# A change to a kernel

A Trainium2 kernel in Tile. Each change is traced through the code before it is run; then its result is given, and at the end why.

## The inputs

From the reference program:

~~~python
kernel_name = 'mk_sandwich_d1_jaxref_r4_4a7449'
_drawn_inputs = setup_inputs
def setup_inputs(seed: int=0):
    np.random.seed(seed)
    _w = jnp.asarray
    def _L0_attn_setup():
        import jax, jax.numpy as jnp
        import numpy as np
        import math
        HIDDEN = 512
        NUM_HEADS = 16
        HEAD_SIZE = HIDDEN // NUM_HEADS
        BATCH = 2
        SEQ = 512
        key = jax.random.key(seed)
        k_x, k_wq, k_bq, k_wo, k_bo = jax.random.split(key, 5)
        scale_in = 1.0 / math.sqrt(HIDDEN)
        return {'x': jax.random.normal(k_x, (BATCH, SEQ, HIDDEN), dtype=jnp.float32), 'Wqkv': jax.random.normal(k_wq, (HIDDEN, 3 * HIDDEN), dtype=jnp.float32) * scale_in, 'bqkv': jax.random.normal(k_bq, (3 * HIDDEN,), dtype=jnp.float32) * 0.01, 'Wo': jax.random.normal(k_wo, (HIDDEN, HIDDEN), dtype=jnp.float32) * scale_in, 'bo': jax.random.normal(k_bo, (HIDDEN,), dtype=jnp.float32) * 0.01}
    _L0_attn_in = _L0_attn_setup()
    def _L0_ffn_setup():
        import jax, jax.numpy as jnp
        import numpy as np
        ZERO_POINT = 128.0
        def _dequant(wq, scale):
            return (wq.astype(jnp.float32) - ZERO_POINT) * scale[:, None]
        key = jax.random.key(seed)
        ks = jax.random.split(key, 7)
        H, I = (512, 2048)
        B, S = (2, 512)
        hidden_state = jax.random.normal(ks[0], (B, S, H), dtype=jnp.float32)
        gate_w = jax.random.randint(ks[1], (I, H), 0, 64, dtype=jnp.int32)
        up_w = jax.random.randint(ks[2], (I, H), 0, 64, dtype=jnp.int32)
        down_w = jax.random.randint(ks[3], (H, I), 0, 64, dtype=jnp.int32)
        gate_scale = jax.random.uniform(ks[4], (I,), dtype=jnp.float32) * 0.02
        up_scale = jax.random.uniform(ks[5], (I,), dtype=jnp.float32) * 0.02
        down_scale = jax.random.uniform(ks[6], (H,), dtype=jnp.float32) * 0.02
        return {'hidden_state': hidden_state, 'gate_w': gate_w, 'gate_scale': gate_scale, 'up_w': up_w, 'up_scale': up_scale, 'down_w': down_w, 'down_scale': down_scale}
    _L0_ffn_in = _L0_ffn_setup()
    _d = {'L0_attn_x': _L0_attn_in['x'], 'L0_attn_Wqkv': _L0_attn_in['Wqkv'], 'L0_attn_bqkv': _L0_attn_in['bqkv'], 'L0_attn_Wo': _L0_attn_in['Wo'], 'L0_attn_bo': _L0_attn_in['bo'], 'L0_ffn_gate_w': _L0_ffn_in['gate_w'], 'L0_ffn_gate_scale': _L0_ffn_in['gate_scale'], 'L0_ffn_up_w': _L0_ffn_in['up_w'], 'L0_ffn_up_scale': _L0_ffn_in['up_scale'], 'L0_ffn_down_w': _L0_ffn_in['down_w'], 'L0_ffn_down_scale': _L0_ffn_in['down_scale']}
    _x0 = _d['L0_attn_x']
    _d['L0_attn_x'] = jax.random.normal(jax.random.fold_in(jax.random.key(seed), 1), (4, 1024, 512), dtype=_x0.dtype)
    del _x0
    return _d
def setup_inputs(seed=0):
    import zlib
    import numpy as np
    out = dict(_drawn_inputs(seed))
    spreads = {}
    factors = {}
    for name, (base, spread) in spreads.items():
        noise = np.random.default_rng([zlib.crc32(name.encode()), seed]).standard_normal(out[name].shape)
        drawn = base * np.exp(spread * noise) if base else spread * noise
        out[name] = jnp.asarray(drawn.astype(out[name].dtype))
    for name, factor in factors.items():
        out[name] = (out[name] * factor).astype(out[name].dtype)
    return out
~~~

## The kernel

This version passes the check below. Parts that the changes do not touch are left out, as marked.

~~~python
import math
from contextlib import ExitStack
import concourse.bass as bass
import concourse.tile as tile
from concourse import mybir
from concourse.bass import ts
from concourse.masks import make_identity
from concourse._compat import with_exitstack
F32 = mybir.dt.float32
# ... lines 10 to 16 stand in the diff
P = 128
MASKED = -10000.0
ZERO_POINT = 128.0
EPS = 1e-5
EXACT = 4096.0 - ZERO_POINT
@with_exitstack
def tile_attn_ffn_sandwich(
    ctx: ExitStack,
    tc: tile.TileContext,
    x: bass.AP,
    wqkv: bass.AP,
    bqk: bass.AP,
    bv: bass.AP,
    wo: bass.AP,
    bo: bass.AP,
    gate_wt: bass.AP,
    gate_s: bass.AP,
    up_wt: bass.AP,
    up_s: bass.AP,
    down_wt: bass.AP,
    down_s: bass.AP,
    out: bass.AP,
):
    nc = tc.nc
    B, S, H = x.shape
    I = gate_wt.shape[1]
    HC = H // P
    D = 32
    HPB = P // D
    NJ = S // P
    NT = B * NJ
    IC = I // P
    GT = 4
    RSQ = 1.0 / math.sqrt(D)
    keep = ctx.enter_context(tc.tile_pool(name="keep", bufs=1))
    dram = ctx.enter_context(
        tc.tile_pool(name="between", bufs=1, space=bass.MemoryType.DRAM)
    )
# ... lines 55 to 69 stand in the diff
        for i, t in enumerate(tiles):
# ... lines 71 to 78 stand in the diff
            dst, src, mv[:, i, 0:1], mv[:, i, 1:2], ALU.subtract, ALU.mult
        )
    with ExitStack() as actx:
# ... lines 82 to 136 stand in the diff
            cpool.tile([P, 4, HPB], F32, tag=f"least{g}", name=f"least{g}")
            for g in range(S // 512)
        ]
        for g, t in enumerate(least):
            nc.gpsimd.memset(t, -MASKED)
        nc.gpsimd.affine_select(
            out=least[-1], in_=least[-1], compare_op=ALU.is_gt, fill=3.0e38,
            base=4 * P - 1, pattern=[[-P, 4], [0, HPB]], channel_multiplier=-1,
        )
        wide = [
            cpool.tile([P, 4, HPB, D], BF16, tag=f"wide{k}", name=f"wide{k}")
            for k in range(2)
# ... lines 149 to 323 stand in the diff
            nc.vector.tensor_tensor(m, m, least[g], ALU.min)
            w = wide[g % 2]
            nc.vector.tensor_copy(w[:, :, :, 0], m)
# ... lines 327 to 498 stand in the diff
        nc.tensor.transpose(pf[:1, :], most, ident)
        top = p4.tile([1, 1], F32, tag="top", name="top")
        nc.vector.tensor_reduce(top, pf[:1, :], AX.X, ALU.max)
        fits = keep.tile([1, 1], I32, tag="fits", name="fits")
        nc.vector.tensor_scalar(fits, top, EXACT, None, ALU.is_le)
    IB = 256
    def ffn(exact):
        MM = F32R if exact else F32
        with ExitStack() as fctx:
            def pool(name, bufs, **kw):
                return fctx.enter_context(
                    tc.tile_pool(name=name, bufs=bufs, reuse_waits="tile", **kw)
                )
            wpool = pool("f_w", 1)
            spool = pool("f_stage", 2)
            p1 = pool("f_1", 1)
            p2 = pool("f_2", 2)
            p4 = pool("f_4", 4)
            ps_acc = pool("f_acc", 1, space=bass.MemoryType.PSUM)
            ps_gu = pool("f_gu", 4, space=bass.MemoryType.PSUM)
            gs_sb = wpool.tile([P, IC], F32, tag="gs", name="gs_sb")
            us_sb = wpool.tile([P, IC], F32, tag="us", name="us_sb")
            ds_sb = wpool.tile([P, H], F32, tag="ds", name="ds_sb")
            nc.sync.dma_start(gs_sb, gate_s)
            nc.sync.dma_start(us_sb, up_s)
            nc.sync.dma_start(ds_sb, down_s.to_broadcast((P, H)))
            gw, uw, dw = [], [], []
            def load_block(blocks, what, src, shape):
                k = len(blocks)
                raw = spool.tile(shape, I32, tag="raw", name=f"raw_{what}{k}")
                nc.sync.dma_start(raw, src)
                w = wpool.tile(shape, MM, tag=f"{what}{k}", name=f"{what}{k}")
                nc.vector.tensor_scalar_add(w, raw, -ZERO_POINT)
# ... lines 532 to 535 left out
            for k in range(I // IB):
                load_block(gw, "g", gsrc[:, :, ts(k, IB)], [P, HC, IB])
                load_block(uw, "u", usrc[:, :, ts(k, IB)], [P, HC, IB])
                load_block(dw, "d", dsrc[:, ts(k, IB // P), :], [P, IB // P, H])
            held = {}
            def rows_of(t0):
                if t0 not in held:
                    b, j = divmod(t0, NJ)
                    t = p2.tile([P, GT, H], F32, tag="x2", name=f"x2_{t0}")
                    nc.sync.dma_start(
                        t, x2[b, j * P : (j + GT) * P, :].rearrange("(i p) h -> p i h", p=P)
# ... lines 547 to 549 left out
            def layernorm_ffn(t0):
                xnT = [
                    p1.tile([P, HC, GT * P], MM, tag=f"xnT2{k}", name=f"xnT2{k}_{t0}")
                    for k in range(1 + exact)
                ]
                rows = rows_of(t0)
                mv = mean_rstd(p4, rows, f"f{t0}")
                for i, row in enumerate(rows):
                    xn = p2.tile([P, H], F32, tag="xn2", name=f"xn2_{t0 + i}")
                    normalized(xn, row, mv, i)
                    pt = ps_gu.tile([P, HC, P], F32, tag="gu", name=f"xt2_{t0 + i}")
                    for c in range(HC):
                        nc.tensor.transpose(pt[:, c, :], xn[:, ts(c, P)], ident)
                    if exact:
                        nc.scalar.copy(xnT[0][:, :, ts(i, P)], pt)
                        nc.vector.tensor_tensor(
# ... lines 566 to 572 stand in the diff
                acc = [
                    ps_acc.tile([P, H], F32, tag=f"acc{i}", name=f"acc_{t0}_{i}")
                    for i in range(GT)
                ]
                def down(i, h):
                    for t in range(GT):
                        for k, part in enumerate(h):
                            nc.tensor.matmul(
                                acc[t],
                                lhsT=part[:, ts(t, P)],
                                rhs=dw[i * P // IB][:, i % (IB // P), :],
                                start=(i == 0 and k == 0),
                                stop=(i == IC - 1 and k == len(h) - 1),
                            )
                prev = None
                for i in range(IC):
                    pg = ps_gu.tile([P, 512], F32, tag="gu", name=f"pg_{t0}_{i}")
                    pu = ps_gu.tile([P, 512], F32, tag="gu", name=f"pu_{t0}_{i}")
                    for dst, w in ((pg, gw), (pu, uw)):
                        for c in range(HC):
                            for k, part in enumerate(xnT):
                                nc.tensor.matmul(
                                    dst,
                                    lhsT=w[i * P // IB][:, c, ts(i % (IB // P), P)],
                                    rhs=part[:, c, :],
                                    start=(c == 0 and k == 0),
                                    stop=(c == HC - 1 and k == len(xnT) - 1),
                                )
                    s = p2.tile([P, 512], F32, tag="s", name=f"s_{t0}_{i}")
                    nc.scalar.activation(s, pg, AF.Silu, scale=gs_sb[:, i : i + 1])
                    h = p2.tile([P, 512], F32, tag="h", name=f"h_{t0}_{i}")
# ... lines 604 to 606 left out
                    parts = [h]
                    if exact:
                        parts = [
                            p2.tile([P, 512], F32R, tag=f"h{k}", name=f"h{k}_{t0}_{i}")
# ... lines 611 to 616 left out
                    prev = parts
                nxt = layernorm_ffn(t0 + GT) if t0 + GT < NT else None
# ... lines 619 to 622 left out
                mv = mean_rstd(p4, [y[:, i, :] for i in range(GT)], f"y{t0}")
# ... lines 624 to 630 left out
                xnT = nxt
# ... lines 632 to 636 left out
def kernel(**inputs):
# ... lines 638 to 642 left out
    H = x.shape[2]
# ... lines 644 to 661 left out
    arrays, args = {}, []
    for name, v in given.items():
        v = np.ascontiguousarray(v)
        arrays[f"in_{name}"] = v
        args.append(
            nc.dram_tensor(f"in_{name}", v.shape, mybir.dt.from_np(v.dtype), kind="ExternalInput").ap()
        )
    args.append(nc.dram_tensor("out_0", x.shape, F32, kind="ExternalOutput").ap())
# ... lines 670 to 673 left out
~~~

## The check

Each version is built for the chip and then run in the instruction-level simulator with its race detector on. The run must end, and the outputs must be finite and agree with the reference within bounds. A version can fail by a data race, a semaphore race, a deadlock, NaN or inf, wrong values, a read of memory that it has not written, or a refusal by the build. The simulator fills memory that was never written with NaN and refuses most reads of bytes that still belong to an earlier tile. Tile gives a tile its slot at its first write; tiles of one tag take their slots in the order in which the code first writes them, while other ready work may be reordered; a deadlock over slots is found when the kernel is built.

## Change 1, to the kernel above

~~~diff
--- before.py
+++ after.py
@@ -10,7 +10,6 @@
 F32R = mybir.dt.float32r
 BF16 = mybir.dt.bfloat16
 I32 = mybir.dt.int32
-U32 = mybir.dt.uint32
 AF = mybir.ActivationFunctionType
 ALU = mybir.AluOpType
 AX = mybir.AxisListType
@@ -55,15 +54,8 @@
     x2 = dram.tile([B, S, H], F32, tag="x2", name="x2")
     ident = keep.tile([P, P], F32, tag="ident", name="ident")
     make_identity(nc, ident)
-    eps = keep.tile([P, 1], F32, tag="eps", name="eps")
-    nc.vector.memset(eps, EPS)
-    turn = [0]
-    def evacuate(dst, src):
-        turn[0] += 1
-        if turn[0] % 2:
-            nc.scalar.copy(dst, src)
-        else:
-            nc.vector.tensor_copy(dst, src)
+    minus_half = keep.tile([P, 1], F32, tag="minus_half", name="minus_half")
+    nc.gpsimd.memset(minus_half, -0.5)
     def mean_rstd(pool, tiles, name):
         n = len(tiles)
         mv = pool.tile([P, n, 2], F32, tag="mv", name=f"mv_{name}")
@@ -71,8 +63,11 @@
             st = pool.tile([P, 6], F32, tag="st", name=f"st_{name}_{i}")
             nc.vector.bn_stats(st, t)
             nc.vector.bn_aggr(mv[:, i, :], st)
-        nc.scalar.activation(mv[:, :, 1], mv[:, :, 1], AF.Sqrt, bias=eps)
-        nc.vector.reciprocal(mv[:, :, 1], mv[:, :, 1])
+        rs = pool.tile([P, n], F32, tag="rs", name=f"rs_{name}")
+        nc.gpsimd.tensor_scalar_add(rs, mv[:, :, 1], EPS)
+        nc.gpsimd.tensor_tensor(
+            mv[:, :, 1], rs, minus_half.to_broadcast((P, n)), ALU.pow
+        )
         return mv
     def normalized(dst, src, mv, i):
         nc.vector.tensor_scalar(
@@ -82,55 +77,72 @@
         cpool = actx.enter_context(tc.tile_pool(name="a_w", bufs=1))
         p1 = actx.enter_context(tc.tile_pool(name="a_1", bufs=1))
         p2 = actx.enter_context(tc.tile_pool(name="a_2", bufs=2))
+        p3 = actx.enter_context(tc.tile_pool(name="a_3", bufs=3))
         p4 = actx.enter_context(tc.tile_pool(name="a_4", bufs=4))
-        ppt = actx.enter_context(tc.tile_pool(name="a_pt", bufs=6))
+        ppt = actx.enter_context(tc.tile_pool(name="a_pt", bufs=5))
+        ps_st = actx.enter_context(
+            tc.tile_pool(name="a_st", bufs=1, space=bass.MemoryType.PSUM)
+        )
         ps_big = actx.enter_context(
-            tc.tile_pool(name="a_big", bufs=3, space=bass.MemoryType.PSUM)
+            tc.tile_pool(name="a_big", bufs=2, space=bass.MemoryType.PSUM)
         )
         ps_acc = actx.enter_context(
             tc.tile_pool(name="a_acc", bufs=1, space=bass.MemoryType.PSUM)
         )
-        wqkv_sb = cpool.tile([P, HC, 3 * H], F32, tag="wqkv", name="wqkv_sb")
+        wsrc = wqkv.rearrange("(c p) n -> p c n", p=P)
+        wqk = {}
+        def load_wqk(hb):
+            for which in range(2):
+                t = cpool.tile([P, HC, P], F32, tag=f"w{which}{hb}", name=f"w{which}{hb}")
+                o = which * H + hb * P
+                nc.scalar.dma_start(t, wsrc[:, :, o : o + P])
+                wqk[which, hb] = t
+        wv_sb = cpool.tile([P, HC, H], F32, tag="wv", name="wv_sb")
         wo_sb = cpool.tile([P, HC, H], F32, tag="wo", name="wo_sb")
         bqk_sb = cpool.tile([P, 2 * HC], F32, tag="bqk", name="bqk_sb")
         bv_sb = cpool.tile([P, H], F32, tag="bv", name="bv_sb")
         bo_sb = cpool.tile([P, H], F32, tag="bo", name="bo_sb")
-        wsrc = wqkv.rearrange("(c p) n -> p c n", p=P)
-        for part in (2, 0, 1):
-            nc.scalar.dma_start(
-                wqkv_sb[:, :, ts(part, H)], wsrc[:, :, ts(part, H)]
-            )
         nc.scalar.dma_start(bqk_sb, bqk)
+        load_wqk(0)
+        nc.scalar.dma_start(wv_sb, wsrc[:, :, 2 * H :])
         nc.scalar.dma_start(bv_sb, bv.to_broadcast((P, H)))
+        for hb in range(1, HC):
+            load_wqk(hb)
+        nc.scalar.dma_start(wo_sb, wo.rearrange("(c p) n -> p c n", p=P))
         nc.scalar.dma_start(bo_sb, bo.to_broadcast((P, H)))
-        nc.scalar.dma_start(wo_sb, wo.rearrange("(c p) n -> p c n", p=P))
+        bq_sb = cpool.tile([P, HC], F32, tag="bq", name="bq_sb")
+        nc.vector.tensor_scalar_mul(bq_sb, bqk_sb[:, :HC], RSQ)
         ident_bf = cpool.tile([P, P], BF16, tag="ident_bf", name="ident_bf")
         nc.vector.tensor_copy(ident_bf, ident)
-        later = cpool.tile([P, P], F32, tag="later", name="later")
-        nc.gpsimd.memset(later, 1.0)
+        bound = cpool.tile([P, P], F32, tag="bound", name="bound")
+        nc.gpsimd.memset(bound, 3.0e38)
         nc.gpsimd.affine_select(
-            out=later, in_=later, compare_op=ALU.is_gt, fill=0.0, base=0,
-            pattern=[[1, P]], channel_multiplier=-1,
-        )
-        laterT = cpool.tile([P, P], F32, tag="laterT", name="laterT")
-        nc.gpsimd.memset(laterT, 1.0)
+            out=bound, in_=bound, compare_op=ALU.is_ge, fill=MASKED, base=0,
+            pattern=[[-1, P]], channel_multiplier=1,
+        )
+        fromq = cpool.tile([P, P], F32, tag="fromq", name="fromq")
+        nc.gpsimd.memset(fromq, 1.0)
         nc.gpsimd.affine_select(
-            out=laterT, in_=laterT, compare_op=ALU.is_gt, fill=0.0, base=0,
+            out=fromq, in_=fromq, compare_op=ALU.is_ge, fill=0.0, base=0,
             pattern=[[-1, P]], channel_multiplier=1,
         )
-        masked = cpool.tile([P, P], F32, tag="masked", name="masked")
+        above = cpool.tile([P, NJ, NJ], F32, tag="above", name="above")
+        nc.gpsimd.memset(above, 0.0)
+        for c in range(1, NJ):
+            nc.gpsimd.memset(above[:, c, 0:c], 1.0)
+        masked = cpool.tile([P, 1], F32, tag="masked", name="masked")
         nc.gpsimd.memset(masked, MASKED)
-        step = cpool.tile([P, NJ, NJ], F32, tag="step", name="step")
-        nc.gpsimd.memset(step, 0.0)
-        for c in range(1, NJ):
-            nc.gpsimd.memset(step[:, c, 0:c], 1.0)
         ones = cpool.tile([P, D], F32, tag="ones", name="ones")
         nc.gpsimd.memset(ones, 1.0)
         ones_bf = cpool.tile([P, P], BF16, tag="ones_bf", name="ones_bf")
         nc.gpsimd.memset(ones_bf, 1.0)
-        behind = cpool.tile([P, S], F32, tag="behind", name="behind")
+        sel = cpool.tile([P, P], BF16, tag="sel", name="sel")
+        nc.gpsimd.memset(sel, 0.0)
+        for h in range(HPB):
+            nc.gpsimd.memset(sel[h * D : h * D + 3, h * D : (h + 1) * D], 1.0)
+        behind = cpool.tile([P, 512], F32, tag="behind", name="behind")
         nc.gpsimd.iota(
-            behind, pattern=[[-1, S]], base=S - 1, channel_multiplier=0,
+            behind, pattern=[[-1, 512]], base=511, channel_multiplier=0,
             allow_small_or_imprecise_dtypes=True,
         )
         least = [
@@ -149,175 +161,62 @@
         ]
         for t in wide:
             nc.gpsimd.memset(t, 0.0)
-        CB = 1024
         blocks = [
-            src[r * P : (r + 1) * P, k * CB : min((k + 1) * CB, src.shape[1])]
+            src[r * P : (r + 1) * P, k * 512 : (k + 1) * 512]
             for src in (gate_wt, up_wt, down_wt)
             for r in range(src.shape[0] // P)
-            for k in range(-(-src.shape[1] // CB))
+            for k in range(src.shape[1] // 512)
         ]
         greatest = keep.tile([P, len(blocks)], F32, tag="greatest", name="greatest")
-        def look_at_weights():
-            for n, src in enumerate(blocks):
-                raw = p2.tile([P, CB], I32, tag="look", name=f"look_{n}")
-                w = src.shape[1]
-                nc.sync.dma_start(raw[:, :w], src)
+        actx.enter_context(
+            tc.manual_schedule(
+                engines={
+                    mybir.EngineType.PE, mybir.EngineType.Activation,
+                    mybir.EngineType.DVE, mybir.EngineType.Pool,
+                }
+            )
+        )
+        G = S // 512
+        steps = [(b, hb, g) for b in range(B) for hb in range(HC) for g in range(G)]
+        at = {}
+        n_periods = 0
+        for step in steps:
+            at[step] = n_periods
+            n_periods += 4 * (step[2] + 1)
+        LEAD = 9
+        state = {}
+        later = []
+        def maxima(step, jj, k, halves):
+            b, hb, g = step
+            if ("nm", step) not in state:
+                state["nm", step] = p3.tile(
+                    [P, 2, 4, HPB], F32, tag="nm", name=f"nm_{b}_{hb}_{g}"
+                )
+            nm = state["nm", step]
+            qT, kT = state["q", b, hb], state["k", b, hb]
+            j = 4 * g + jj
+            n = min((j + 1) * P - 512 * k, 512)
+            for u in halves:
+                sc = ps_big.tile([P, 2, 512], F32, tag="big", name=f"sc_{b}_{hb}_{j}_{k}_{u}")
+                for h in (2 * u, 2 * u + 1):
+                    nc.tensor.matmul(
+                        sc[:, h % 2, :n],
+                        lhsT=qT[h * D : (h + 1) * D, ts(j, P)],
+                        rhs=kT[h * D : (h + 1) * D, 512 * k : 512 * k + n],
+                        start=True,
+                        stop=True,
+                    )
+                if k == g:
+                    nc.vector.tensor_tensor(
+                        sc[:, :, n - P : n], sc[:, :, n - P : n],
+                        bound.unsqueeze(1).to_broadcast((P, 2, P)), ALU.min,
+                    )
                 nc.vector.tensor_reduce(
-                    greatest[:, n : n + 1], raw[:, :w], AX.X, ALU.max,
-                    apply_absolute_value=True,
-                )
-                yield
-        looks = look_at_weights()
-        state = {}
-        def layernorm_in(b):
-            xnT = p1.tile([P, HC, S], F32, tag="xnT", name=f"xnT_{b}")
-            state["xnT", b] = xnT
-            src = x[b].rearrange("(j p) h -> p j h", p=P)
-            rows = []
-            for j in range(0, NJ, 2):
-                xr = p2.tile([P, 2, H], F32, tag="xr", name=f"xr_{b}_{j}")
-                nc.sync.dma_start(xr, src[:, j : j + 2, :])
-                rows.append(xr)
-                mv = mean_rstd(p4, [xr[:, i, :] for i in range(2)], f"a{b}_{j}")
-                pt = ps_big.tile([P, 2, HC, P], F32, tag="big", name=f"xt_{b}_{j}")
-                for i in range(2):
-                    xn = p2.tile([P, H], F32, tag="xn", name=f"xn_{b}_{j + i}")
-                    normalized(xn, xr[:, i, :], mv, i)
-                    for c in range(HC):
-                        nc.tensor.transpose(pt[:, i, c, :], xn[:, ts(c, P)], ident)
-                for i in range(2):
-                    evacuate(xnT[:, :, ts(j + i, P)], pt[:, i])
-                yield
-        def project_v(b, tiles):
-            xnT = state["xnT", b]
-            if ("v", b) not in state:
-                state["v", b] = p2.tile([P, NJ, H], F32, tag="v", name=f"v_{b}")
-            v = state["v", b]
-            for j0 in tiles:
-                pv = ps_big.tile([P, 2, H], F32, tag="big", name=f"pv_{b}_{j0}")
-                for i in range(2):
-                    for c in range(HC):
-                        nc.tensor.matmul(
-                            pv[:, i, :],
-                            lhsT=xnT[:, c, ts(j0 + i, P)],
-                            rhs=wqkv_sb[:, c, 2 * H : 3 * H],
-                            start=(c == 0),
-                            stop=(c == HC - 1),
-                        )
-                    if i == 0:
-                        yield
-                for i in range(2):
-                    nc.vector.tensor_tensor(v[:, j0 + i, :], pv[:, i, :], bv_sb, ALU.add)
-                yield
-        def project_qk(b, hb):
-            xnT = state["xnT", b]
-            for which in range(2):
-                pq = ps_big.tile([P, S], F32, tag="big", name=f"pq_{b}_{hb}_{which}")
-                for g in range(S // 512):
-                    for c in range(HC):
-                        nc.tensor.matmul(
-                            pq[:, ts(g, 512)],
-                            lhsT=wqkv_sb[:, c, which * H + hb * P : which * H + (hb + 1) * P],
-                            rhs=xnT[:, c, ts(g, 512)],
-                            start=(c == 0),
-                            stop=(c == HC - 1),
-                        )
-                    if g == 0:
-                        yield
-                t = p2.tile([P, S], F32, tag=f"qk{which}", name=f"qk_{b}_{hb}_{which}")
-                bias = bqk_sb[:, which * HC + hb : which * HC + hb + 1]
-                if which == 0:
-                    nc.vector.tensor_scalar(t, pq, bias, RSQ, ALU.add, ALU.mult)
-                else:
-                    nc.scalar.activation(t, pq, AF.Identity, bias=bias)
-                state["qk"[which], b, hb] = t
-                yield
-        def later_v(b, hb):
-            v = state["v", b]
-            pz = ps_big.tile([P, 512], F32, tag="big", name=f"pz_{b}_{hb}")
-            for c in range(1, NJ):
-                nc.tensor.matmul(
-                    pz[:, :NJ],
-                    lhsT=v[:, c, ts(hb, P)],
-                    rhs=step[:, c, :],
-                    start=(c == 1),
-                    stop=(c == NJ - 1),
-                )
-            vz = p2.tile([P, NJ], F32, tag="vz", name=f"vz_{b}_{hb}")
-            nc.vector.tensor_copy(vz, pz[:, :NJ])
-            yield
-            pl = ps_big.tile([P, NJ, P], F32, tag="big", name=f"pl_{b}_{hb}")
-            for j in range(NJ):
-                nc.tensor.matmul(
-                    pl[:, j, :], lhsT=v[:, j, ts(hb, P)], rhs=laterT, start=True, stop=True
-                )
-            vl = p1.tile([P, NJ, P], F32, tag="vl", name=f"vl_{b}_{hb}")
-            nc.vector.tensor_tensor(
-                vl, pl, vz.unsqueeze(2).to_broadcast((P, NJ, P)), ALU.add
-            )
-            state["vl", b, hb] = vl.rearrange("p j n -> p (j n)")
-            yield
-        def project_out(b, tiles):
-            src = x[b].rearrange("(j p) h -> p j h", p=P)
-            dst = x2[b].rearrange("(j p) h -> p j h", p=P)
-            for j0 in tiles:
-                xr = p2.tile([P, 2, H], F32, tag="xr", name=f"xo_{b}_{j0}")
-                nc.sync.dma_start(xr, src[:, j0 : j0 + 2, :])
-                py = ps_big.tile([P, 2, H], F32, tag="big", name=f"py_{b}_{j0}")
-                y = p1.tile([P, 2, H], F32, tag="y", name=f"y_{b}_{j0}")
-                for i in range(2):
-                    for c in range(HC):
-                        nc.tensor.matmul(
-                            py[:, i, :],
-                            lhsT=state["o", b, c][:, ts(j0 + i, P)],
-                            rhs=wo_sb[:, c, :],
-                            start=(c == 0),
-                            stop=(c == HC - 1),
-                        )
-                    if i == 0:
-                        yield
-                for i in range(2):
-                    nc.vector.tensor_tensor(y[:, i, :], py[:, i, :], bo_sb, ALU.add)
-                mv = mean_rstd(p4, [y[:, i, :] for i in range(2)], f"o{b}_{j0}")
-                for i in range(2):
-                    normalized(y[:, i, :], y[:, i, :], mv, i)
-                nc.gpsimd.tensor_tensor(xr, xr, y, ALU.add)
-                nc.sync.dma_start(dst[:, j0 : j0 + 2, :], xr)
-                yield
-        def maxima(b, hb, g):
-            qT, kT = state["q", b, hb], state["k", b, hb]
-            nm = p4.tile([P, 2, 4, HPB], F32, tag="nm", name=f"nm_{b}_{hb}_{g}")
-            for jj in range(4):
-                j = 4 * g + jj
-                for k in range(g + 1):
-                    n = min((j + 1) * P - 512 * k, 512)
-                    sc = [
-                        ps_big.tile([P, 2, 512], F32, tag="big", name=f"sc_{b}_{hb}_{j}_{k}_{u}")
-                        for u in range(2)
-                    ]
-                    for h in range(HPB):
-                        nc.tensor.matmul(
-                            sc[h // 2][:, h % 2, :n],
-                            lhsT=qT[h * D : (h + 1) * D, ts(j, P)],
-                            rhs=kT[h * D : (h + 1) * D, 512 * k : 512 * k + n],
-                            start=True,
-                            stop=True,
-                        )
-                    for u in range(2):
-                        if k == g:
-                            nc.vector.copy_predicated(
-                                sc[u][:, :, n - P : n],
-                                later.bitcast(U32).unsqueeze(1).to_broadcast((P, 2, P)),
-                                masked.unsqueeze(1).to_broadcast((P, 2, P)),
-                            )
-                        nc.vector.tensor_reduce(
-                            nm[:, k, jj, 2 * u : 2 * u + 2], sc[u][:, :, :n],
-                            AX.X, ALU.max, negate=True,
-                        )
-                    yield
-            state["nm"] = nm
-        def shift_rows(b, hb, g):
-            nm = state["nm"]
+                    nm[:, k, jj, 2 * u : 2 * u + 2], sc[:, :, :n], AX.X, ALU.max, negate=True
+                )
+        def shift_parts(step):
+            g = step[2]
+            nm = state["nm", step]
             m = nm[:, 0]
             if g:
                 nc.vector.tensor_tensor(m, m, nm[:, 1], ALU.min)
@@ -327,172 +226,347 @@
             nc.vector.tensor_tensor(m, m, w[:, :, :, 0], ALU.subtract)
             nc.vector.tensor_copy(w[:, :, :, 1], m)
             nc.vector.tensor_tensor(w[:, :, :, 2], m, w[:, :, :, 1], ALU.subtract)
+        def shift_rows(step):
+            b, hb, g = step
+            w = wide[g % 2]
             pm = ps_big.tile([P, 4, P], BF16, tag="big", name=f"pm_{b}_{hb}_{g}")
             for jj in range(4):
                 nc.tensor.transpose(
                     pm[:, jj, :], w[:, jj].rearrange("p h d -> p (h d)"), ident_bf
                 )
-            mT = p2.tile([P, 512], BF16, tag="mT", name=f"mT_{b}_{hb}_{g}")
+            mT = p3.tile([P, 512], BF16, tag="mT", name=f"mT_{b}_{hb}_{g}")
             nc.scalar.copy(mT, pm.rearrange("p j n -> p (j n)"))
-            state["mT"] = mT
-        def masked_part(b, hb, g):
-            mT, vl = state["mT"], state["vl", b, hb]
+            state["mT", step] = mT
+        def masked_part(step):
+            b, hb, g = step
+            mT, vl = state["mT", step], state["vl", b, hb]
             pb = ps_big.tile([P, 512], F32, tag="big", name=f"pb_{b}_{hb}_{g}")
-            for h in range(HPB):
-                nc.tensor.matmul(
-                    pb[h * D : (h + 1) * D, :],
-                    lhsT=ones_bf[h * D : h * D + 3, :D],
-                    rhs=mT[h * D : h * D + 3, :],
-                    start=True,
-                    stop=True,
-                )
+            nc.tensor.matmul(pb, lhsT=sel, rhs=mT, start=True, stop=True)
             w = p1.tile([P, 512], F32, tag="w", name=f"w_{b}_{hb}_{g}")
-            nc.scalar.activation(w, pb, AF.Exp, bias=masked[:, 0:1])
-            nc.gpsimd.tensor_scalar_min(w, w, 1.0)
-            t1 = p1.tile([P, 512], F32, tag="t1", name=f"t1_{b}_{hb}_{g}")
-            t2 = p1.tile([P, 512], F32, tag="t2", name=f"t2_{b}_{hb}_{g}")
-            nc.gpsimd.tensor_tensor(t1, w, vl[:, ts(g, 512)], ALU.mult)
-            nc.gpsimd.tensor_tensor(t2, w, behind[:, ts(g, 512)], ALU.mult)
-            return t1, t2
-        def weights(b, hb, g, c):
-            qT, kT, mT = state["q", b, hb], state["k", b, hb], state["mT"]
+            nc.scalar.activation(w, pb, AF.Exp, bias=masked)
+            if g == G - 1:
+                nc.gpsimd.memset(w[:, 511:512], 0.0)
+            t1 = p2.tile([P, 512], F32, tag="t1", name=f"t1_{b}_{hb}_{g}")
+            t2 = p2.tile([P, 512], F32, tag="t2", name=f"t2_{b}_{hb}_{g}")
+            nc.gpsimd.tensor_tensor(t1, w, vl[:, 512 * g + 1 : 512 * g + 513], ALU.mult)
+            nc.gpsimd.tensor_scalar_add(t2, behind, float(S - 512 * (g + 1)))
+            nc.gpsimd.tensor_tensor(t2, t2, w, ALU.mult)
+            state["extra", step] = t1, t2
+        def weights(step, c, u):
+            b, hb, g = step
+            qT, kT, mT = state["q", b, hb], state["k", b, hb], state["mT", step]
             q0 = max(c * P, 512 * g)
             n = 512 * (g + 1) - q0
-            st = [
-                ps_big.tile([P, 2, 512], F32, tag="big", name=f"st_{b}_{hb}_{g}_{c}_{u}")
-                for u in range(2)
-            ]
-            for h in range(HPB):
+            st = ps_st.tile([P, 2, 512], F32, tag="st", name=f"st_{b}_{hb}_{g}_{c}_{u}")
+            for h in (2 * u, 2 * u + 1):
                 nc.tensor.matmul(
-                    st[h // 2][:, h % 2, :n],
+                    st[:, h % 2, :n],
                     lhsT=ones_bf[h * D : h * D + 3, :],
                     rhs=mT[h * D : h * D + 3, 512 - n :],
                     start=True,
                     stop=False,
                 )
-            for h in range(HPB):
+            for h in (2 * u, 2 * u + 1):
                 nc.tensor.matmul(
-                    st[h // 2][:, h % 2, :n],
+                    st[:, h % 2, :n],
                     lhsT=kT[h * D : (h + 1) * D, ts(c, P)],
                     rhs=qT[h * D : (h + 1) * D, q0 : q0 + n],
                     start=False,
                     stop=True,
                 )
-            got = []
-            for u in range(2):
-                pT = ppt.tile([P, 2, 512], F32, tag="pT", name=f"pT_{b}_{hb}_{g}_{c}_{u}")
-                nc.scalar.activation(pT[:, :, :n], st[u][:, :, :n], AF.Exp)
-                if c >= 4 * g:
-                    nc.gpsimd.affine_select(
-                        out=pT[:, :, :P], in_=pT[:, :, :P], compare_op=ALU.is_ge, fill=0.0,
-                        base=0, pattern=[[0, 2], [1, P]], channel_multiplier=-1,
-                    )
-                got.append(pT)
-            return got
-        def values(b, hb, g, c, pT, po, pd):
+            pT = ppt.tile([P, 2, 512], F32, tag="pT", name=f"pT_{b}_{hb}_{g}_{c}_{u}")
+            nc.scalar.activation(pT[:, :, :n], st[:, :, :n], AF.Exp)
+            if c >= 4 * g:
+                nc.gpsimd.affine_select(
+                    out=pT[:, :, :P], in_=pT[:, :, :P], compare_op=ALU.is_ge, fill=0.0,
+                    base=0, pattern=[[0, 2], [1, P]], channel_multiplier=-1,
+                )
+            state["pT", step, c, u] = pT
+        def values(step, c):
+            b, hb, g = step
             v = state["v", b]
             n = 512 * (g + 1) - max(c * P, 512 * g)
             first, last = c == 0, c == 4 * g + 3
-            for out_, of in ((po, None), (pd, ones)):
+            if first:
+                for t in ("po", "pd"):
+                    state[t] = ps_acc.tile([P, 512], F32, tag=t, name=f"{t}_{b}_{hb}_{g}")
+            pT = [state.pop(("pT", step, c, u)) for u in range(2)]
+            for t in ("po", "pd"):
                 for h in range(HPB):
                     nc.tensor.matmul(
-                        out_[h * D : (h + 1) * D, 512 - n :],
-                        lhsT=v[:, c, hb * P + h * D : hb * P + (h + 1) * D] if of is None else of,
+                        state[t][h * D : (h + 1) * D, 512 - n :],
+                        lhsT=v[:, c, hb * P + h * D : hb * P + (h + 1) * D] if t == "po" else ones,
                         rhs=pT[h // 2][:, h % 2, :n],
                         start=first,
                         stop=last,
                     )
-        def finish(b, hb, g, po, pd, t1, t2):
-            o = state["o", b, hb]
-            nc.vector.tensor_tensor(t2, pd, t2, ALU.add)
-            nc.vector.tensor_tensor(t1, po, t1, ALU.add)
-            nc.vector.reciprocal(t2, t2)
-            nc.gpsimd.tensor_tensor(o[:, ts(g, 512)], t1, t2, ALU.mult)
-        def run(*parts):
-            for part in parts:
-                yield from part
-        def drain(part):
-            for _ in part:
-                pass
-        G = S // 512
-        steps = [(b, hb, g) for b in range(B) for hb in range(HC) for g in range(G)]
-        def lazy(make, *args):
-            yield from make(*args)
-        def filler(b, hb, g):
-            last = hb == HC - 1
-            if g == 0:
-                if not last:
-                    yield from project_qk(b, hb + 1)
-                elif b + 1 < B:
-                    yield from project_qk(b + 1, 0)
-                return
-            if hb == 0 and b > 0:
-                yield from project_out(b - 1, (0, 2))
-            if hb == 1 and b > 0:
-                yield from project_out(b - 1, (4, 6))
-            if hb == 2 and b + 1 < B:
-                yield from layernorm_in(b + 1)
-                yield from project_v(b + 1, (0, 2))
-            if last and b + 1 < B:
-                yield from project_v(b + 1, (4, 6))
-            if not last:
-                yield from later_v(b, hb + 1)
-            elif b + 1 < B:
-                yield from later_v(b + 1, 0)
-        def pieces_of(b, hb, g):
-            if g == 0:
-                return 4
-            n = 2
-            n += 4 if hb < 2 and b > 0 else 0
-            n += 8 if hb == 2 and b + 1 < B else 0
-            n += 4 if hb == 3 and b + 1 < B else 0
-            return n
-        drain(layernorm_in(0))
-        drain(project_qk(0, 0))
-        drain(project_v(0, range(0, NJ, 2)))
-        drain(later_v(0, 0))
-        drain(maxima(0, 0, 0))
-        shift_rows(0, 0, 0)
-        for at, (b, hb, g) in enumerate(steps):
+        def finish(step):
+            b, hb, g = step
             if g == 0:
                 state["o", b, hb] = (p2 if hb == 0 else p1).tile(
                     [P, S], F32, tag=f"o{hb}", name=f"o_{b}_{hb}"
                 )
-            ahead = steps[at + 1] if at + 1 < len(steps) else None
-            lead = maxima(*ahead) if ahead else iter(())
-            n_lead = (4 if ahead[2] == 0 else 8) if ahead else 0
-            fill = filler(b, hb, g)
-            n_fill = pieces_of(b, hb, g)
-            n = 4 * (g + 1)
-            po = ps_acc.tile([P, 512], F32, tag="po", name=f"po_{b}_{hb}_{g}")
-            pd = ps_acc.tile([P, 512], F32, tag="pd", name=f"pd_{b}_{hb}_{g}")
-            done = [0, 0]
-            prev = None
-            extra = None
-            for c in range(n):
-                pT = weights(b, hb, g, c)
-                if c == 0:
-                    extra = masked_part(b, hb, g)
-                while done[0] < min(n_lead, -(-n_lead * (c + 1) // (n - 1))):
-                    next(lead, None)
-                    done[0] += 1
-                if prev is not None:
-                    values(b, hb, g, c - 1, prev, po, pd)
-                while done[1] < n_fill * (c + 1) // n:
-                    next(fill, None)
-                    done[1] += 1
-                if g:
-                    next(looks, None)
-                prev = pT
-            drain(lead)
-            drain(fill)
-            if ahead:
-                nxt = (state["q", ahead[0], ahead[1]],)
-                shift_rows(*ahead)
-            values(b, hb, g, n - 1, prev, po, pd)
-            finish(b, hb, g, po, pd, *extra)
-        drain(looks)
-        drain(project_out(B - 1, range(0, NJ, 2)))
+            o = state["o", b, hb]
+            t1, t2 = state.pop(("extra", step))
+            nc.vector.tensor_tensor(t2, state["pd"], t2, ALU.add)
+            nc.vector.tensor_tensor(t1, state["po"], t1, ALU.add)
+            def divide(k):
+                nc.vector.reciprocal(t2[:, ts(k, P)], t2[:, ts(k, P)])
+                nc.gpsimd.tensor_tensor(
+                    o[:, ts(4 * g + k, P)], t1[:, ts(k, P)], t2[:, ts(k, P)], ALU.mult
+                )
+            for k in range(4):
+                later.append(lambda k=k: divide(k))
+        def ln_load(b, j):
+            xr = p3.tile([P, H], F32, tag="xr", name=f"xr_{b}_{j}")
+            nc.sync.dma_start(xr, x[b, j * P : (j + 1) * P, :])
+            state["xr", b, j] = xr
+        def ln_stats(b, j):
+            state["mv", b, j] = mean_rstd(p4, [state["xr", b, j]], f"a{b}_{j}")
+        def ln_norm(b, j):
+            xn = p2.tile([P, H], F32, tag="xn", name=f"xn_{b}_{j}")
+            normalized(xn, state.pop(("xr", b, j)), state.pop(("mv", b, j)), 0)
+            state["xn", b, j] = xn
+        def ln_turn(b, j):
+            if j == 0:
+                state["xnT", b] = p1.tile([P, HC, S], F32, tag="xnT", name=f"xnT_{b}")
+            xn = state.pop(("xn", b, j))
+            pt = ps_big.tile([P, HC, P], F32, tag="big", name=f"xt_{b}_{j}")
+            for c in range(HC):
+                nc.tensor.transpose(pt[:, c, :], xn[:, ts(c, P)], ident)
+            nc.scalar.copy(state["xnT", b][:, :, ts(j, P)], pt)
+        def project_qk(b, hb, which, q):
+            xnT = state["xnT", b]
+            name = "qk"[which], b, hb
+            if name not in state:
+                state[name] = p3.tile([P, S], F32, tag=f"qk{which}", name=f"qk_{b}_{hb}_{which}")
+            pq = ps_big.tile([P, 256], F32, tag="big", name=f"pq_{b}_{hb}_{which}_{q}")
+            for c in range(HC):
+                nc.tensor.matmul(
+                    pq,
+                    lhsT=wqk[which, hb][:, c, :],
+                    rhs=xnT[:, c, ts(q, 256)],
+                    start=(c == 0),
+                    stop=(c == HC - 1),
+                )
+            t = state[name][:, ts(q, 256)]
+            if which == 0:
+                nc.scalar.activation(t, pq, AF.Identity, bias=bq_sb[:, hb : hb + 1], scale=RSQ)
+            else:
+                nc.scalar.activation(t, pq, AF.Identity, bias=bqk_sb[:, HC + hb : HC + hb + 1])
+        def project_v(b, j, half):
+            xnT = state["xnT", b]
+            if ("v", b) not in state:
+                state["v", b] = p2.tile([P, NJ, H], F32, tag="v", name=f"v_{b}")
+            pv = ps_big.tile([P, 256], F32, tag="big", name=f"pv_{b}_{j}_{half}")
+            for c in range(HC):
+                nc.tensor.matmul(
+                    pv,
+                    lhsT=xnT[:, c, ts(j, P)],
+                    rhs=wv_sb[:, c, ts(half, 256)],
+                    start=(c == 0),
+                    stop=(c == HC - 1),
+                )
+            nc.vector.tensor_tensor(
+                state["v", b][:, j, ts(half, 256)], pv, bv_sb[:, ts(half, 256)], ALU.add
+            )
+        def later_v(b, hb, half):
+            v = state["v", b]
+            if half == 0:
+                state["vl", b, hb] = p1.tile([P, S + 1], F32, tag="vl", name=f"vl_{b}_{hb}")
+                nc.gpsimd.memset(state["vl", b, hb][:, S : S + 1], 0.0)
+            vl = state["vl", b, hb]
+            pl = ps_big.tile([P, 4, P], F32, tag="big", name=f"pl_{b}_{hb}_{half}")
+            for i in range(4):
+                nc.tensor.matmul(
+                    pl[:, i, :], lhsT=v[:, 4 * half + i, ts(hb, P)], rhs=fromq,
+                    start=True, stop=True,
+                )
+            nc.scalar.copy(
+                vl[:, 512 * half : 512 * (half + 1)], pl.rearrange("p i n -> p (i n)")
+            )
+            if half == 0:
+                return
+            by_tile = vl[:, :S].rearrange("p (j n) -> p j n", n=P)
+            z2 = p1.tile([P, NJ, NJ], F32, tag="z2", name=f"z2_{b}_{hb}")
+            nc.vector.tensor_tensor(
+                z2, above.rearrange("p c j -> p j c"),
+                by_tile[:, :, 0].unsqueeze(1).to_broadcast((P, NJ, NJ)), ALU.mult,
+            )
+            z1 = p1.tile([P, NJ], F32, tag="z1", name=f"z1_{b}_{hb}")
+            nc.vector.tensor_reduce(z1, z2, AX.X, ALU.add)
+            nc.gpsimd.tensor_tensor(
+                by_tile, by_tile, z1.unsqueeze(2).to_broadcast((P, NJ, P)), ALU.add
+            )
+        def project_out(b, j, half):
+            if half == 0:
+                xo = p2.tile([P, H], F32, tag="xo", name=f"xo_{b}_{j}")
+                nc.sync.dma_start(xo, x[b, j * P : (j + 1) * P, :])
+                state["y"] = p2.tile([P, H], F32, tag="y", name=f"y_{b}_{j}"), xo
+            y, xo = state["y"]
+            py = ps_big.tile([P, 256], F32, tag="big", name=f"py_{b}_{j}_{half}")
+            for c in range(HC):
+                nc.tensor.matmul(
+                    py,
+                    lhsT=state["o", b, c][:, ts(j, P)],
+                    rhs=wo_sb[:, c, ts(half, 256)],
+                    start=(c == 0),
+                    stop=(c == HC - 1),
+                )
+            nc.vector.tensor_tensor(y[:, ts(half, 256)], py, bo_sb[:, ts(half, 256)], ALU.add)
+            if half == 1:
+                state["ymv", b, j] = mean_rstd(p4, [y], f"o{b}_{j}"), y, xo
+        def store_out(b, j):
+            mv, y, xo = state.pop(("ymv", b, j))
+            normalized(y, y, mv, 0)
+            nc.gpsimd.tensor_tensor(xo, xo, y, ALU.add)
+            nc.sync.dma_start(x2[b, j * P : (j + 1) * P, :], xo)
+        def look(n):
+            raw = p2.tile([P, 512], I32, tag="look", name=f"look_{n}")
+            nc.sync.dma_start(raw, blocks[n])
+            nc.vector.tensor_reduce(
+                greatest[:, n : n + 1], raw, AX.X, ALU.max, apply_absolute_value=True
+            )
+        FULL, TURN, LATER = 1.75, 0.45, 0.9
+        work = []
+        def put(cost, due, ready, f, *args):
+            work.append((cost, due, ready, lambda: f(*args)))
+        def put_qk(b, hb):
+            i = at[b, hb, 0]
+            return [
+                (FULL, i - LEAD, i - 24, project_qk, b, hb, w, q)
+                for q in range(S // 256) for w in range(2)
+            ]
+        def put_ln(b, due):
+            got = []
+            for j in range(NJ + 3):
+                def stage(j=j):
+                    if j < NJ:
+                        ln_load(b, j)
+                    if 0 <= j - 1 < NJ:
+                        ln_stats(b, j - 1)
+                    if 0 <= j - 2 < NJ:
+                        ln_norm(b, j - 2)
+                    if 0 <= j - 3 < NJ:
+                        ln_turn(b, j - 3)
+                got.append((TURN if j >= 3 else 0.1, due, -99, stage))
+            return got
+        def put_v(b, due):
+            return [
+                (FULL, due, -99, project_v, b, j, half) for j in range(NJ) for half in range(2)
+            ]
+        def put_later(b, hb):
+            i = at[b, hb, 0]
+            return [(LATER, i, -99 if hb == 0 and b == 0 else i - 6, later_v, b, hb, half)
+                    for half in range(2)]
+        def put_out(b, tiles, due, ready):
+            got = []
+            for j in tiles:
+                for half in range(2):
+                    def piece(j=j, half=half):
+                        if half == 0 and ("ymv", b, j - 1) in state:
+                            store_out(b, j - 1)
+                        project_out(b, j, half)
+                    got.append((FULL, due, ready, piece))
+            if tiles[-1] == NJ - 1:
+                got.append((0.1, due, ready, lambda: store_out(b, NJ - 1)))
+            return got
+        def mix(*lists):
+            keyed = [((i + 1) / len(l), k, w) for k, l in enumerate(lists) for i, w in enumerate(l)]
+            return [w for _, _, w in sorted(keyed, key=lambda t: t[:2])]
+        END = n_periods
+        first = put_ln(0, -LEAD) + put_qk(0, 0)
+        for w in first:
+            put(*w)
+        for w in put_v(0, 0) + put_later(0, 0) + put_qk(0, 1):
+            put(*w)
+        for b in range(B):
+            p0 = at[b, 0, 0]
+            if b:
+                for w in mix(put_out(b - 1, range(4, 8), p0 + 14, p0 + 2), put_qk(b, 2)):
+                    put(*w)
+            else:
+                for w in put_qk(b, 2):
+                    put(*w)
+            for w in put_later(b, 1) + put_qk(b, 3):
+                put(*w)
+            if b + 1 < B:
+                for w in put_ln(b + 1, p0 + 26) + mix(
+                    put_v(b + 1, p0 + 46), put_later(b, 2) + put_qk(b + 1, 0)
+                ):
+                    put(*w)
+                for w in put_later(b, 3):
+                    put(*w)
+                for w in mix(
+                    put_out(b, range(4), p0 + 48, p0 + 42), put_qk(b + 1, 1)
+                ) + put_later(b + 1, 0):
+                    put(*w)
+            else:
+                for w in put_later(b, 2) + put_later(b, 3):
+                    put(*w)
+                for w in put_out(b, range(4), END, p0 + 42):
+                    put(*w)
+        todo = [0]
+        def fill(p):
+            spent = 0.0
+            rate, total = 0.0, 0.0
+            for cost, due, ready, f in work[todo[0] :]:
+                total += cost
+                rate = max(rate, total / max(due - p, 1))
+            spare[0] += rate
+            while todo[0] < len(work) and spare[0] >= work[todo[0]][0] / 2:
+                cost, due, ready, f = work[todo[0]]
+                if p < ready:
+                    spare[0] = 0.0
+                    break
+                f()
+                spare[0] -= cost
+                todo[0] += 1
+        spare = [0.0]
+        for _ in range(len(first)):
+            work[todo[0]][3]()
+            todo[0] += 1
+        units = [
+            (step, jj, k) for step in steps for jj in range(4) for k in range(step[2] + 1)
+        ]
+        tiles = [(step, c) for step in steps for c in range(4 * (step[2] + 1))]
+        looks = iter(range(len(blocks)))
+        pending = []
+        for p in range(-LEAD, n_periods + 1):
+            unit = units[p + LEAD] if p + LEAD < len(units) else None
+            now = tiles[p] if 0 <= p < n_periods else None
+            before = tiles[p - 1] if p >= 1 else None
+            for u in range(2):
+                if now:
+                    weights(*now, u)
+                if unit:
+                    maxima(*unit, [1 - u])
+                if later:
+                    later.pop(0)()
+                if u == 0 and before:
+                    values(*before)
+                    if before[1] == 4 * before[0][2] + 3:
+                        finish(before[0])
+            for step in pending:
+                shift_rows(step)
+            pending = []
+            if unit and unit[1] == 3 and unit[2] == unit[0][2]:
+                shift_parts(unit[0])
+                pending.append(unit[0])
+            if now and now[1] == 0:
+                masked_part(now[0])
+            fill(p)
+            if p >= 0 and p % 2:
+                n = next(looks, None)
+                if n is not None:
+                    look(n)
+        assert todo[0] == len(work), (todo, len(work))
+        while later:
+            later.pop(0)()
+        for n in looks:
+            look(n)
+        for w in put_out(B - 1, range(4, 8), 0, 0):
+            w[3]()
         pf = ps_big.tile([P, P], F32, tag="big", name="pf")
         most = p4.tile([P, 1], F32, tag="most", name="most")
         nc.vector.tensor_reduce(most, greatest, AX.X, ALU.max)
@@ -566,7 +640,7 @@
                             xnT[1][:, :, ts(i, P)], pt, xnT[0][:, :, ts(i, P)], ALU.subtract
                         )
                     else:
-                        evacuate(xnT[0][:, :, ts(i, P)], pt)
+                        nc.scalar.copy(xnT[0][:, :, ts(i, P)], pt)
                 return xnT
             xnT = layernorm_ffn(0)
             for t0 in range(0, NT, GT):
~~~

### Trace

1. Hunks in order.
- Header: `U32` goes.
- Constants and `mean_rstd`: `eps` and `evacuate` go. `minus_half` is new, and the rsqrt becomes Pool `tensor_scalar_add` plus `pow`, with tag `rs`.
- Attention pools: `p3` is new, `ppt` is 5, `ps_st` (1), `ps_big` (2). Weights are split into `w{which}{hb}` and `wv`. Masks become `bound`, `fromq`, `above`, `sel`, and a 512-wide `behind`.
- Body: `tc.manual_schedule` on four engines. Generators become functions called by a period loop (`LEAD = 9`) and a work list with due and ready periods.
- `shift_rows` through `look`: tiles `mT`, `vl`, `t1`, `t2`, `pT`, `po`, `pd`, `xr`, `xn`, `xnT`, `v`, `y`, `xo`.
- FFN: `evacuate` becomes `nc.scalar.copy`.

2. Space. PSUM: `st` is 4 KiB, so 2 banks. `big` is 2 x 2 banks. `po` and `pd` take one each. That is 8 of 8. SBUF per partition, roughly: a_w 44 KiB, a_1 35, a_2 64, a_3 33, a_pt 20, keep about 1. The sum is near 197 KiB against about 208, so it fits.

3. `mean_rstd`. `rs` is written by Pool from `mv[:, :, 1]`, then `pow` with -0.5 writes back. All operands are SBUF and both shapes are [P, n]. `minus_half` is memset before. Nothing of Pool touches PSUM here. The Trainium skill does not list `pow` for Pool, so a small doubt stays. No printed line still names `eps`, `turn` or `U32`.

4. Does program order on four engines close a cycle over slots? It can only if a tile is first written before the last reader of its slot's former tile in the code. Periods: S=1024, G=2, so a g=0 step has 4, g=1 has 8, a head block 12, a batch 48, 192 in all. Units and tiles per step agree, so `maxima` leads by exactly 9.
- `big`: every user evacuates before the next allocation.
- `st`: `exp` of half u follows its matmuls before the next half.
- `pT`: at most three live (two of c-1, one of c) before `values` pops two; five slots.
- `po`/`pd`: the last `values` and `finish` fall in the next step's first period, and its own c=0 `values` one period later.
- `xr`: load j, stats j-1, norm j-2, three slots; j-3 was normalized a stage earlier. `xn`: two live, two slots.
- `t1`/`t2`: divides end two periods into the next step; the step after next starts at least four in.
No cycle appears.

5. `mT` timing. A g=0 step's units end at at-6, so `shift_rows` runs at at-5. For g=1 they end at at-2 and it runs at at-1. `weights` starts at at. `wide[g % 2]` is rewritten two steps later, after its transposes.

6. `qk` tags, three slots. Head block n+3 is ready at its start minus 24, which is block n's start plus 12. Block n's last `weights` is at start plus 11. `fill` follows `weights` in a period, so the reads are earlier in code.

7. `vl`, one slot. `later_v` is ready at i-6. The previous block's g=1 `masked_part` is at i-8. It closes. `xnT`: `put_ln(b+1)` follows `put_qk(b, 3)` in the FIFO, its last reader.

8. `o` tiles. (0,3,0) finishes at p=40; divides pop one at 40, two at 41, the last in u=0 of 42. `project_out` of tiles 0-3 is ready at 42, and `fill` is last. The second half is likewise finished in period 50, ready 50. `o1` of batch 1 is first written at 64, and the outs of tiles 4-7 are due 62.

9. Does `fill` really meet the due periods? It runs an item at `spare >= cost/2`, so spare may stand at -0.875, and a 0.9 `later_v` might then miss its due; `masked_part` would read unwritten `vl`. The worked numbers follow.
- Start: rate 43.8/12 = 3.65, bound by `qk` (0,1). Nine periods give 32.85, above the 29.8 that `later_v(0,0)` needs.
- p=12 to 21: starting at spare 0 with 63.5/24, `later_v(0,2)` completes at p=21, due 24. Blocked at 22 and 23, spare is zeroed.
- p=24: 36.8 left for 12 periods. Spare runs -0.433, 0.844, 0.499, 0.116, -0.316, -0.808, 0.367, 0.027, -0.398, 0.785, 0.81; at p=35 the last FULL and both halves run, due 36.
- p=42: 29.8 over 6; p=47 ends with both halves of (1,0), due 48.
- p=50: 29.9 over 10; spare reaches 0.214 after p=58, and p=59 has 3.764 for the remaining 3.55. Met, due 60.
- Later batches repeat this from spare 0.214; (1,2) is done at 69, due 72.

10. Last batch, the thinnest case: p=156, 15.8 over 12. The seventh `qk` piece leaves spare -0.359 at p=164. p=165 adds 1.183, giving 0.824, so nothing runs. p=166 adds 1.775: 2.599, then 0.849, then -0.051, so the eighth piece and the first half run. p=167 adds 0.9: 0.849, so the second half runs, due 168. (3,3) is ready 174 and runs at 174 and 175. The outs are ready 186, due 192, and `fill` still runs at 192, so the assertion holds.

11. Values of the masked part. `fromq` gives inclusive suffix sums, and `z1` adds `by_tile[c, 0]` over c > j. Query q needs keys above q, which is `vl[q+1]`, read from `512 * g + 1`. Column S is memset to 0. `t2` is 511-i plus S-512(g+1), which equals S-1-q. `w` is exp(-max-10000), and `least` caps -max at 10000, so dropping the min with 1 is harmless; row 1023, uncapped, gets its `memset` of 0. `sel` picks the three written rows of each 32; other rows of `wide` are zeroed.

12. PSUM rules. In `maxima` and `weights` the two heads of a half use different row tiles and different banks (`h % 2`). The skill's PSUM page says different row tiles may not share a bank at once; here they do not. `po` and `pd` use one quadrant per head, and `first_mm` clears bank by quadrant. The c=0 pass covers all 512 columns. The in-place `ALU.min` has one PSUM input and fp32 output.

13. Remaining reads. `nm` has all jj and both halves written before `shift_parts`. `look` makes 16+16+16=48 blocks, each filling its 512 columns, all within 96 odd periods. `store_out(b, 3)` is called by the piece for j=4. `bq_sb` is `RSQ` times the bias, matching `scale=RSQ`.

14. Weighing. No printed line leads to a failure. The riskiest new access is the `vl` read in `masked_part` against `later_v`'s due; the arithmetic of `rate = max(rate, total / max(due - p, 1))` closes it at every block, narrowest at p=167. What is left is whether Pool takes `pow` and how `manual_schedule` behaves. A pass is expected.

Verdict before the run: it passes the check (chance of passing: 83 in 100).

### Result

The version passed the check.

## Why change 1 passed

A near version deadlocked:

~~~text
DeadlockException: Deadlock detected!
Tile xo_0_2_2972 (needed by I-2973, InstDMACopy from kernel.py::404) is waiting for a slot of tag 'xo' of pool 'a_2' (bufs=2); all of that tag's slots are held by xo_0_0_2789, xo_0_1_2866.
Tile xr_1_3_1397 (needed by I-1398, InstDMACopy from kernel.py::322) is waiting for a slot of tag 'xr' of pool 'a_3' (bufs=3); all of that tag's slots are held by xr_1_0_1375, xr_1_1_1377, xr_1_2_1386.
Tile t1_0_0_1_827 (needed by I-829, InstTensorTensor from kernel.py::251) is waiting for a slot of tag 't1' of pool 'a_1' (bufs=1); all of that tag's slots are held by t1_0_0_0_615.
[cut]
~~~

From that version to this one:

~~~diff
--- before.py
+++ after.py
@@ -247,6 +247,6 @@
             if g == G - 1:
                 nc.gpsimd.memset(w[:, 511:512], 0.0)
-            t1 = p1.tile([P, 512], F32, tag="t1", name=f"t1_{b}_{hb}_{g}")
-            t2 = p1.tile([P, 512], F32, tag="t2", name=f"t2_{b}_{hb}_{g}")
+            t1 = p2.tile([P, 512], F32, tag="t1", name=f"t1_{b}_{hb}_{g}")
+            t2 = p2.tile([P, 512], F32, tag="t2", name=f"t2_{b}_{hb}_{g}")
             nc.gpsimd.tensor_tensor(t1, w, vl[:, 512 * g + 1 : 512 * g + 513], ALU.mult)
             nc.gpsimd.tensor_scalar_add(t2, behind, float(S - 512 * (g + 1)))
@@ -435,5 +435,5 @@
             i = at[b, hb, 0]
             return [
-                (FULL, i - LEAD, i - 12 - LEAD - 12, project_qk, b, hb, w, q)
+                (FULL, i - LEAD, i - 24, project_qk, b, hb, w, q)
                 for q in range(S // 256) for w in range(2)
             ]
@@ -469,4 +469,6 @@
                         project_out(b, j, half)
                     got.append((FULL, due, ready, piece))
+            if tiles[-1] == NJ - 1:
+                got.append((0.1, due, ready, lambda: store_out(b, NJ - 1)))
             return got
         def mix(*lists):
@@ -566,5 +568,4 @@
         for w in put_out(B - 1, range(4, 8), 0, 0):
             w[3]()
-        store_out(B - 1, NJ - 1)
         pf = ps_big.tile([P, P], F32, tag="big", name="pf")
         most = p4.tile([P, 1], F32, tag="most", name="most")
~~~

The version holds at a place where program order and slots meet: `t1` and `t2` must outlive their step. `finish` for a step runs in the first period of the next step and only queues its four `divide` pieces in `later`. Of these, one is popped in u=1 of that period, two in the next, the last in u=0 of the third. `masked_part` of the new step runs in the first period, after one pop, and first-writes the new `t1` and `t2`. So two tiles of each tag are live. `t1 = p2.tile(...)` gives two slots, and the step after next starts at least four periods later, when the divides are done.

The near version took both from `p1`, one slot. Its message says so: `t1_0_0_1_827`, needed by `I-829`, waits while `t1_0_0_0_615` holds the tag's only slot. The remaining divides that would release it come later in the code, and `tc.manual_schedule` names Pool and DVE, whose code order therefore stands (inferred from its use, not printed). The `xo` and `xr` waits are likely consequences. The repair also moves the `project_qk` ready period from `i - 33` to `i - 24` and adds `store_out(b, NJ - 1)` to `put_out`. By step 6's count `i - 33` is block n's start plus 3, before its last `weights` at plus 11, so a wait on the `qk` tags was possible too; the printed part of the message names none, and this run does not separate the three changes. The deciding rule, a slot given at first write, is the checker's; the lifetime comes from the code. The near version was refused while building, so nothing reached a chip.

The trace in hindsight. The forecast was right. Step 4 decided it: its line "divides end two periods into the next step; the step after next starts at least four in" is exactly the lifetime that the near version broke. Steps 6, 9 and 10 recount: 36 less 24 gives start plus 12, 63.5/24, 36.8 over 12, 29.9 over 10, and 2.599 then 0.849 at p=166 and 167. Step 14 ranked the `vl` read as riskiest, while the near run failed at `t1`. Steps 3 and 14 rested on a guess about Pool `pow` and `tc.manual_schedule`; the pass settles both for the checker only, and shows nothing of the chip.

To carry over. When a change fixes the order of engines by hand and defers a tile's last readers into a later period, count the tiles of that tag that are live together before the last deferred reader in code order, and compare with the pool's `bufs`.
